# A change to a kernel

A Trainium2 kernel in raw Bass. Each change is traced through the code before it is run; then its result is given, and at the end why.

## The inputs

From the reference program:

~~~python
kernel_name = 'mk_adj_preln_d4_adj_r2_cad9c5'
~~~

The reference program's inputs, by name, type and shape:

~~~text
x: float32 [16, 512, 128]
adj: float32 [512, 512]
L0_gnn_W1: float32 [128, 128]
L0_gnn_b1: float32 [128]
L0_gnn_W2: float32 [128, 128]
L0_gnn_b2: float32 [128]
L1_gnn_Wg0: float32 [128, 128]
L1_gnn_bg0: float32 [128]
L1_gnn_Wg1: float32 [128, 128]
L1_gnn_bg1: float32 [128]
L1_gnn_Wih: float32 [4, 512, 128]
L1_gnn_Whh: float32 [4, 512, 128]
L1_gnn_bih: float32 [4, 512]
L1_gnn_bhh: float32 [4, 512]
L2_gnn_W1: float32 [256, 128]
L2_gnn_b1: float32 [256]
L2_gnn_g1: float32 [256]
L2_gnn_be1: float32 [256]
L2_gnn_W2: float32 [128, 256]
L2_gnn_b2: float32 [128]
L2_gnn_g2: float32 [128]
L2_gnn_be2: float32 [128]
L3_gnn_Wqkv: float32 [128, 384]
L3_gnn_Wo: float32 [128, 128]
~~~

## The kernel

This version passes the check below. Parts that the changes do not touch are left out, as marked.

~~~python
from contextlib import ExitStack, contextmanager
import concourse.bass as bass
from concourse import mybir
F32=mybir.dt.float32
ALU=mybir.AluOpType
ACT=mybir.ActivationFunctionType
AX=mybir.AxisListType
P=128
N=512
NT=N//P
class Steps:
    def __init__(self, sem, base=0):
        self.sem, self.base, self.n = sem, base, 0
    def inc(self, ins):
        self.n += 1
        ins.then_inc(self.sem, 1)
    def at(self):
        return self.base + self.n
def column(ap3, i):
    return ap3[:, :, bass.ds(i, 1)].rearrange("p t o -> p (t o)")
def constants(nc, sem, ident, ones, below, sub):
    filled=sem("filled"); shaped=sem("shaped")
    with nc.Block() as block:
        @block.gpsimd
        def _(pool):
# ... lines 26 to 29 left out
            nc.gpsimd.affine_select(out=below[:],in_=below[:],compare_op=ALU.is_gt,fill=0.0,base=-1,pattern=[[P,NT],[-1,N]],channel_multiplier=1).then_inc(shaped,1)
            nc.gpsimd.affine_select(out=sub[:],in_=sub[:],compare_op=ALU.is_equal,fill=0.0,base=-1,pattern=[[P,NT],[-1,N]],channel_multiplier=1).then_inc(shaped,1)
            pool.wait_ge(shaped,3)
def laplacian(nc, sem, psum, ident, adj_dram, adj, adjT, deg, L):
    with ExitStack() as c:
        sb1=lambda n,s: c.enter_context(nc.sbuf_tensor(n,s,F32))
# ... lines 36 to 38 left out
        with nc.Block() as block:
# ... lines 40 to 55 left out
            def _(act):
                for t in range(NT):
                    act.wait_ge(tr,t+1)
                    nc.scalar.copy(adjT[:,t,:],psum[t][:]).then_inc(copied,1)
                act.wait_ge(step,5+NT)
                nc.scalar.activation(st[:,4,:],st[:,3,:],ACT.Sqrt).then_inc(rt,1)
            @block.vector
            def _(v):
                k=Steps(step)
                def link(ins):
                    k.inc(ins); v.wait_ge(step,k.at())
                v.wait_ge(loaded,16)
                nc.vector.tensor_reduce(st[:,0,:],adj[:],AX.X,ALU.add).then_inc(step,1); k.n+=1
# ... lines 69 to 86 left out
                assert k.n==DIS
# ... lines 88 to 93 left out
                        k.inc(nc.vector.scalar_tensor_tensor(out=b[:,t,t*P:(t+1)*P],in0=ident[:],scalar=st[:,3,t:t+1],in1=b[:,t,t*P:(t+1)*P],op0=ALU.mult,op1=ALU.add))
                v.wait_ge(bc,1)
                link(nc.vector.tensor_copy(row[:],psum[4][:]))
                for t in range(NT):
                    k.inc(nc.vector.scalar_tensor_tensor(out=L[:,t,:],in0=tmp[:,t,:],scalar=st[:,7,t:t+1],in1=row[:],op0=ALU.mult,op1=ALU.mult))
                    k.inc(nc.vector.tensor_tensor(LT[:,t,:],tmp2[:,t,:],row[:],ALU.mult))
                v.wait_ge(step,k.at())
                for t in range(NT):
                    link(nc.vector.scalar_tensor_tensor(out=L[:,t,:],in0=LT[:,t,:],scalar=st[:,7,t:t+1],in1=L[:,t,:],op0=ALU.mult,op1=ALU.add))
                for t in range(NT):
                    link(nc.vector.tensor_scalar(L[:,t,:],L[:,t,:],0.5,None,ALU.mult))
# ... lines 105 to 291 stand in the diff
        blk=sb1("diag_blk",[P,NT,P]); dc=sb1("d_col",[P,NT]); ab=sb1("abs_de",[P,2,N]); mx=sb1("max_de",[P,2]); ki=c.enter_context(nc.sbuf_tensor("k_int",[P,NT],mybir.dt.int32))
        step=sem("diag_step"); bc=sem("diag_bc"); io=sem("diag_iota")
        with nc.Block() as block:
            @block.gpsimd
            def _(pool):
                nc.gpsimd.iota(ki[:],[[P,NT]],base=0,channel_multiplier=1).then_inc(io,1)
            @block.tensor
            def _(pe):
                pe.wait_ge(step,NT+1)
                for t in range(NT):
                    ins=nc.tensor.matmul(psum[0][:,t*P:(t+1)*P],dc[:,t:t+1].broadcast_to([P,P]),ident[:],start=True,stop=True)
                ins.then_inc(bc,1)
            @block.vector
            def _(v):
                k=Steps(step)
                def link(ins):
                    k.inc(ins); v.wait_ge(step,k.at())
                for t in range(NT):
                    k.inc(nc.vector.tensor_tensor(blk[:,t,:],A_cols[:,t,t*P:(t+1)*P],ident[:],ALU.mult))
                v.wait_ge(step,k.at())
                link(nc.vector.tensor_reduce(dc[:],blk[:],AX.X,ALU.add))
                v.wait_ge(io,1)
                k.inc(nc.vector.tensor_copy(k_index[:],ki[:]))
                k.inc(nc.vector.memset(e[:,0:1],0.0))
                k.inc(nc.vector.memset(e[:,N:N+1],0.0))
                link(nc.vector.tensor_scalar(e[:,1:N],esub[:,0:N-1],-1.0,None,ALU.mult))
                v.wait_ge(bc,1)
                link(nc.vector.tensor_copy(d[:],psum[0][:]))
                k.inc(nc.vector.tensor_scalar(neg_d[:],d[:],-1.0,None,ALU.mult))
                link(nc.vector.scalar_tensor_tensor(out=neg_e2[:],in0=e[:],scalar=-1.0,in1=e[:],op0=ALU.mult,op1=ALU.mult))
                k.inc(nc.vector.tensor_scalar(neg_e2[:],neg_e2[:],-E2_MIN,None,ALU.min))
                k.inc(nc.vector.scalar_tensor_tensor(out=ab[:,0,:],in0=d[:],scalar=-1.0,in1=d[:],op0=ALU.mult,op1=ALU.max))
                link(nc.vector.scalar_tensor_tensor(out=ab[:,1,:],in0=e[:,0:N],scalar=-1.0,in1=e[:,0:N],op0=ALU.mult,op1=ALU.max))
                link(nc.vector.tensor_reduce(mx[:],ab[:],AX.X,ALU.max))
                link(nc.vector.scalar_tensor_tensor(out=bound[:],in0=mx[:,1:2],scalar=2.0,in1=mx[:,0:1],op0=ALU.mult,op1=ALU.add))
                link(nc.vector.tensor_scalar(bound[:],bound[:],1.001,1e-20,ALU.mult,ALU.add))
# ... lines 328 to 330 left out
UNROLL=16
LEVELS=5
LANES=1+LEVELS
LEAF=N>>LEVELS
PIVOT=1e-30
E2_MIN=1e-36
def eigenvalues(nc, sem, psum, ident, neg_d, neg_e2, bound, k_index, lam):
    with ExitStack() as c:
        sb1=lambda n,s: c.enter_context(nc.sbuf_tensor(n,s,F32))
# ... lines 340 to 343 left out
        step=sem("sturm_step"); points=sem("points_ready"); xd_ready=sem("x_less_d_ready"); swp=sem("sturm_row"); io=sem("grid_iota"); ready=sem("pivots_ready"); counted=sem("pivots_counted"); flagged=sem("pivots_flagged"); gcount=sem("grid_counted"); gps=sem("grid_ps")
# ... lines 345 to 348 left out
        with nc.Block() as block:
# ... lines 350 to 376 left out
            def _(act):
                def sweep(s):
                    for h in range(HALVES):
                        act.wait_ge(ready,s*HALVES+(h+1))
                        if h>=2: act.wait_ge(counted,s*HALVES+(h-1))
                        nc.scalar.activation(flag[:,h%2],ring[:,h%2].rearrange("p a u k -> p (a u k)"),ACT.Sign,bias=pivot[:,0:1]).then_inc(flagged,1)
# ... lines 383 to 385 left out
            def _(v):
                k=Steps(step)
                def link(ins):
                    k.inc(ins); v.wait_ge(step,k.at())
                def counts(s):
# ... lines 391 to 394 left out
                    for h in range(HALVES):
                        v.wait_ge(xd_ready,s*HALVES+(h+1))
                        for u in range(UNROLL):
                            for op in range(2):
                                for dr in range(2):
                                    a=h*UNROLL+u
                                    slot=u if dr==0 else UNROLL-1-u
                                    if at[dr]: v.wait_ge(swp,at[dr])
                                    R,S=rr[:,dr],ring[:,h%2,dr,slot,:]
# ... lines 404 to 457 left out
def eigenvectors(nc, sem, psum, ident, d, e, lam, Z, Zt):
    with ExitStack() as c:
        sb1=lambda n,s: c.enter_context(nc.sbuf_tensor(n,s,F32))
        LW=LANES*NT
# ... lines 462 to 469 left out
        DEEP=4
        LD=[[psum[2*i+dr][:,0:LEAF*LW] for dr in range(2)] for i in range(DEEP)]
        with nc.Block() as block:
# ... lines 473 to 483 left out
            def _(v):
                k=Steps(step)
                def link(ins):
                    k.inc(ins); v.wait_ge(step,k.at())
# ... lines 488 to 497 left out
                for l in range(1,LANES):
                    h=N>>l; n=(1<<l)-1; m=h//LEAF
                    k.inc(nc.vector.memset(ek[:,h:N:h,l],0.0))
                    cut=ea[:,h:N:h].unsqueeze(2).broadcast_to([P,n,NT])
# ... lines 502 to 540 left out
def vectors_from_factors(nc, sem, psum, ident, d, e, lam, fac, ek, Z, Zt):
    with ExitStack() as c:
        sb1=lambda n,s: c.enter_context(nc.sbuf_tensor(n,s,F32))
# ... lines 544 to 546 left out
        step=sem("vec2_step"); io=sem("vec2_iota"); bc=sem("lam_bc"); sq=sem("norm2_ready"); rt=sem("norm_root"); zt_ready=sem("zt_ready"); zp=sem("z_ps")
        sc=lambda j: s4[:,j,:]
        MN,MXP,NRM,Y,R,INV,ZL,RHO,VU,VAL,ACTV,REM,SGN,T0,T1=range(15)
        with nc.Block() as block:
# ... lines 551 to 572 left out
            def _(v):
                k=Steps(step)
                def link(ins):
                    k.inc(ins); v.wait_ge(step,k.at())
# ... lines 577 to 624 left out
                for l in range(1,LANES):
                    h=N>>l; nb=N//(2*h)
                    sweep(l)
                    C,V_,I=cz[:,:,0:nb],cv[:,:,0:nb],ind[:,:,0:nb]
                    below=lambda b: b[:,:,h-1:N:2*h]
# ... lines 630 to 659 left out
def back_transform(nc, sem, psum, ident, V, tau, U, UT):
    with ExitStack() as c:
        sb1=lambda n,s: c.enter_context(nc.sbuf_tensor(n,s,F32))
# ... lines 663 to 665 left out
        with nc.Block() as block:
# ... lines 667 to 716 left out
            def _(v):
                n=Steps(ps); k=Steps(dv)
                loc=sem("bt_local"); ll=Steps(loc)
                def link(ins):
                    k.inc(ins); v.wait_ge(dv,k.at())
                v.wait_ge(mk,2)
                v.wait_ge(ps,3*NT)
# ... lines 724 to 730 left out
                v.wait_ge(ps,3*NT+1)
                link(nc.vector.tensor_copy(MT[0][:].rearrange("p b c -> p (b c)"),psum[6][:]))
                link(nc.vector.tensor_tensor(TT[0][:],MT[0][:],ident[:].unsqueeze(1).broadcast_to([P,NT,P]),ALU.add))
                for q in range(1,7):
                    o=(q-1)%2
                    v.wait_ge(ps,3*NT+1+2*(q-1)+1)
                    link(nc.vector.tensor_copy(M[1-o][:].rearrange("p b c -> p (b c)"),psum[0][:]))
                    link(nc.vector.tensor_copy(MT[1-o][:].rearrange("p b c -> p (b c)"),psum[1][:]))
                    v.wait_ge(ps,3*NT+1+2*q)
# ... lines 740 to 743 left out
                for x,b in enumerate(reversed(range(NT))):
                    v.wait_ge(ps,p0+3*x+1)
                    link(nc.vector.tensor_copy(W[:],psum[3][:]))
                    v.wait_ge(ps,p0+3*x+2)
                    link(nc.vector.tensor_copy(W2[:],psum[7][:]))
                    v.wait_ge(ps,p0+3*x+3)
                    for t in range(b,NT):
                        ins=nc.vector.tensor_tensor(U[:,t,:],U[:,t,:],psum[t if t<3 else 4][:],ALU.subtract)
                        if t<NT-1: ll.inc(ins); v.wait_ge(loc,ll.at())
                    link(ins)
                for t in range(NT):
                    v.wait_ge(ps,p0+3*NT+t+1)
                    link(nc.vector.tensor_copy(UT[:,t,:],psum[5 if t==3 else t][:]))
def symmetric_eigenvectors(nc, sem, psum, ident, ones, adj_dram, adj, adjT, deg, U, UT):
    with ExitStack() as c:
        def scope():
            stack=c.enter_context(ExitStack())
            return stack, lambda name,shape: stack.enter_context(nc.sbuf_tensor(name,shape,F32))
        _,sb=scope()
        A=UT; V=sb("V",[P,NT,N]); tau=sb("tau",[P,N]); d=sb("d",[P,N]); e=sb("e",[P,N+1]); lam=sb("lam",[P,NT])
        subdiagonal,sb=scope()
        esub=sb("esub",[P,N])
        masks,sb=scope()
# ... lines 767 to 777 stand in the diff
        back_transform(nc,sem,psum,ident,V,tau,U,UT)
B=16
D=128
GROUP=4
EPS=1e-5
MAX_SKIP=4
def batch(ap4, b):
    return ap4[:, :, bass.ds(b, 1), :].rearrange("p t o d -> p t (o d)")
def load_parameters(nc, sem, psum, ident, prm, w):
    with ExitStack() as c:
        sb1=lambda n,s: c.enter_context(nc.sbuf_tensor(n,s,F32))
        rows=sb1("param_rows",[NROWS,P]); lw=[sb1("wih_in",[P,16,P]),sb1("whh_in",[P,16,P])]; w1=sb1("l2w1_in",[P,2,P]); w2=sb1("l2w2_in",[P,2*P])
        ld=sem("param_loaded"); tp=sem("param_ps"); ev=sem("param_done")
        with nc.Block() as block:
            @block.sync
            def _(sp):
                n=0
                def get(dst,src):
                    sp.dma_start(dst,src).then_inc(ld,16)
                for t in range(NT):
                    get(w["X"][:,t],prm["x"][:,t*P:(t+1)*P,:].rearrange("b p d -> p b d"))
                for name,(r,k) in ROWS.items():
                    src=prm[name]
                    src=src.rearrange("a (g j) -> (a g) j",j=P) if len(src.shape)==2 else src.rearrange("(g j) -> g j",j=P)
# ... lines 802 to 826 left out
            def _(v):
                for q in range(8):
                    v.wait_ge(tp,q+1)
                    dst=(w["WihT"],w["WhhT"])[q//4][:,(q%4)*4:(q%4)*4+4,:].rearrange("p g k -> p (g k)")
                    nc.vector.tensor_scalar(dst,psum[q][:],(1.0,0.5)[q//4],None,ALU.mult).then_inc(ev,1)
                v.wait_ge(tp,9)
                nc.vector.tensor_copy(w["cols"][:],psum[0][:,0:NROWS]).then_inc(ev,1)
# ... lines 834 to 837 left out
                nc.vector.tensor_tensor(w["gate_bias"][:,0],w["cols"][:,0:16],w["cols"][:,16:32],ALU.add).then_inc(ev,1)
# ... lines 839 to 841 left out
ROWS={"L1_gnn_bih":(0,16),"L1_gnn_bhh":(16,16),"L0_gnn_b1":(32,1),"L2_gnn_b1":(33,2),"L2_gnn_g1":(35,2),"L2_gnn_be1":(37,2),"L2_gnn_b2":(39,1),"L2_gnn_g2":(40,1),"L2_gnn_be2":(41,1),"L1_gnn_bg0":(42,1)}
NROWS=43
NLOADS=NT+len(ROWS)+4+6+2
def layernorm_relu(nc, sem, tag, X, H):
    with ExitStack() as c:
        sb1=lambda n,s: c.enter_context(nc.sbuf_tensor(n+tag,s,F32))
        bs=sb1("ln_bn",[P,NT,B,6]); st=sb1("ln_stats",[P,8,NT,B])
        stats=sem("ln_stats"+tag); step=sem("ln_step"+tag); vr=sem("ln_var"+tag); rt=sem("ln_root"+tag); co=sem("ln_coef"+tag); ou=sem("ln_out"+tag); last=sem("ln_last"+tag)
        MEAN,DIF,VAR,Y,Q,RS,NB=range(7)
        ACT_T=NT-1
        with nc.Block() as block:
# ... lines 853 to 855 left out
                def link(ins):
                    k.inc(ins); v.wait_ge(step,k.at())
# ... lines 858 to 891 left out
            def _(act):
                def root(t):
# ... lines 894 to 906 left out
def two_layers(nc, sem, tag, psum, H, M1, W1, b1, bias1, W2, b2row, M2, X=None, HT=None):
    with ExitStack() as c:
        sb1=lambda n,s: c.enter_context(nc.sbuf_tensor(n+tag,s,F32))
# ... lines 910 to 913 left out
        AGG,HID,OUT,Y=psum[0:2],psum[2:4],psum[4:6],psum[6:8]
# ... lines 915 to 1002 left out
def lstm_pass(nc, sem, psum, p, HT, WihT, WhhT, gate_bias):
# ... lines 1004 to 1006 left out
    cols=512 if whole else 2*per_batch
# ... lines 1008 to 1017 left out
    with ExitStack() as c:
        sb1=lambda n,s: c.enter_context(nc.sbuf_tensor(n+tag,s,F32))
        gt=sb1("gates",[P,2,4,cols]); C=sb1("cell2",[P,2,cols]); th=sb1("tanh_c",[P,2,cols]); h2=sb1("state2",[P,2,cols]); fa=sb1("forget",[P,2,cols]); ia=sb1("input",[P,2,cols])
        gates_ps=sem("gates_ps"+tag); gates_sb=sem("gates_sb"+tag); cell=sem("cell"+tag); tc=sem("tanh_c"+tag); st=sem("state"+tag); outd=sem("window_out"+tag); loc=sem("lstm_step"+tag)
        I,F_,G,O=range(4)
# ... lines 1023 to 1099 left out
def add_transposed(nc, sem, tag, psum, ident, HT, X, scale=None, bias=None):
    with ExitStack() as c:
        sb1=lambda n,s: c.enter_context(nc.sbuf_tensor(n+tag,s,F32))
# ... lines 1103 to 1131 left out
        sb1=lambda n,s: c.enter_context(nc.sbuf_tensor(n,s,F32))
        st=sb1("gm_stats",[P,6,NT]); row=sb1("gm_row",[P,N]); rs=sb1("gm_rowsum",[P,NT])
        step=sem("gm_step"); rt=sem("gm_root"); ps=sem("gm_ps"); dg=sem("gm_deg")
# ... lines 1135 to 1151 left out
                def link(ins):
                    k.inc(ins); v.wait_ge(step,k.at())
# ... lines 1154 to 1172 left out
def batchnorm_layers(nc, sem, psum, ident, H, HQ, AhT, W1T, W2T, cols, X):
    with ExitStack() as c:
        sb1=lambda n,s: c.enter_context(nc.sbuf_tensor(n,s,F32))
        Pm=sb1("pre1",[P,2,B,N]); st1=sb1("bn_stats1",[P,2,B,6]); st2=sb1("bn_stats2",[P,B,6]); ag=sb1("bn_aggr",[P,3,2]); co=sb1("bn_coef",[P,8,3]); scl=sb1("bn_scale",[P,3]); bia=sb1("bn_bias",[P,3])
        def coefficients(tag, lo, hi, stats):
# ... lines 1178 to 1180 left out
            VAR,Y,R,Z,RS=(co[:,i,lo:hi] for i in range(5))
# ... lines 1182 to 1189 left out
                    def link(ins):
                        k.inc(ins); v.wait_ge(step,k.at())
# ... lines 1192 to 1277 left out
        sb1=lambda n,s: c.enter_context(nc.sbuf_tensor(n,s,F32))
# ... lines 1279 to 1407 left out
def semaphores(nc):
    made=[]
    def sem(name):
        made.append(nc.alloc_semaphore(name=name)); return made[-1]
# ... lines 1412 to 1418 left out
        psum=[c.enter_context(nc.psum_tensor(f"ps{i}",[P,512],F32)) for i in range(8)]
        ident=sb("ident",[P,P]); ones=sb("ones",[P,P]); deg=sb("deg",[P,NT])
# ... lines 1421 to 1423 left out
        w={"X":sb("x",[P,NT,B,D]),"WihT":sb("WihT",[P,16,P]),"WhhT":sb("WhhT",[P,16,P]),"cols":sb("param_cols",[P,NROWS]),"L2W1T":sb("L2W1T",[P,2*P]),"L2W2T":sb("L2W2T",[P,2*P]),"gate_bias":sb("gate_bias",[P,2,16]),
           "L0_gnn_b2":sb("l0b2_row",[P,D]),"L1_gnn_bg1":sb("bg1_row",[P,D])}
        for n in ("L0_gnn_W1","L0_gnn_W2","L1_gnn_Wg0","L1_gnn_Wg1","L3_gnn_Wo"): w[n]=sb(n,[P,P])
        w["L3_gnn_Wqkv"]=sb("Wqkv",[P,3*P])
        parts=ExitStack(); sem=parts.enter_context(semaphores(nc))
        load_parameters(nc,sem,psum,ident,args,w)
        X=w["X"]; H=sb("h",[P,NT,B,D]); cols=w["cols"]
# ... lines 1431 to 1463 left out
~~~

## The check

Each version is built for the chip and then run in the instruction-level simulator with its race detector on. The run must end, and the outputs must be finite and agree with the reference within bounds. A version can fail by a data race, a semaphore race, a deadlock, NaN or inf, wrong values, a read of memory that it has not written, or a refusal by the build. The simulator fills memory that was never written with NaN and refuses most reads of bytes that still belong to an earlier tile. The race detector takes semaphore waits and drains, with what follows from them, as order. Queue order serves between TensorE's matmuls and transposes, except in the row-tile case below; on another engine it does not order a compute instruction's write after an earlier compute instruction's read, whatever the distance. It also counts as data races, when nothing orders them, two engines on one PSUM bank and 32-partition quadrant, reads included; two matmuls from different row tiles of one tiling mode into one bank and quadrant; and two Pool instructions in which different Q7 cores both read or both write the same 16 partitions, the cores being counted from each operand's start partition. A wait on an engine's compute instruction covers its earlier compute instructions. Most reads of SBUF or PSUM bytes last written under another tensor's name are refused, padding included.

## Change 1, to the kernel above

~~~diff
--- before.py
+++ after.py
@@ -105,187 +105,279 @@
                 for t in range(NT):
                     link(nc.vector.tensor_tensor(L[:,t,t*P:(t+1)*P],L[:,t,t*P:(t+1)*P],ident[:],ALU.subtract))
 DIS=6+NT+8
-STEPS=16
-GAPS=((0,2,1,2,1,2,3),(0,3,0,1,1,1,2),(0,3,0,1,1,0,0),(0,1,0,1,0,0,0))
-def tridiagonalise(nc, sem, psum, ident, ones, below, sub, A, V, tau, esub, cols):
+PANEL=8
+DOT_BLOCKS=(NT-1,)
+DELTA=1e-12
+TINY=1e-30
+def panel_block(p): return PANEL*p//P
+def panel_lag(p): return 3 if panel_block(p)<2 else 2
+def version(m):
+    v=0
+    while PANEL*(v+1)+panel_lag(v)<=m: v+=1
+    return v
+def slot(m):
+    return PANEL-1-m%PANEL if m//PANEL%2==0 else PANEL+m%PANEL
+def pending(m):
+    s=[slot(q) for q in range(max(1,PANEL*version(m)),m)]
+    return (min(s),max(s)+1) if s else None
+def copies_of(v):
+    return sum(NT-panel_block(p) for p in range(v))
+def tridiagonalise(nc, sem, psum, ident, ones, below, sub, A0, A1_, V, tau, esub):
     with ExitStack() as c:
         sb1=lambda n,s: c.enter_context(nc.sbuf_tensor(n,s,F32))
-        acol=sb1("next_col",[P,NT]); acol0=sb1("next_col_part",[P,NT]); cn=sb1("A_col",[P,NT]); xp=sb1("x_and_alpha",[P,2,NT]); vc=sb1("v_col",[P,NT]); nvt=sb1("neg_tau_v",[P,NT]); pr=sb1("p_row_col",[P,NT])
-        px=sb1("A_x_col",[P,NT]); pc=sb1("p_col",[P,NT]); ntp=sb1("neg_tau_p",[P,NT]); junk=sb1("products",[P,NT,N]); small=sb1("small_products",[P,5,NT]); nrm=sb1("norm_parts",[P,3]); dots=sb1("dot_parts",[P,2]); s=sb1("refl",[P,16]); has_refl=sb1("has_reflector",[P,N]); mb=sb1("below_cols",[P,NT,STEPS]); ms=sb1("sub_cols",[P,NT,STEPS]); tiny=sb1("tiny",[P,1])
-        x_ready=sem("x_ready"); norm_ps=sem("norm_ps"); xrow_ps=sem("xrow_ps"); s2_ps=sem("s2_ps"); root=sem("root"); col_kept=sem("col_kept"); Acol_ready=sem("Acol_ready"); refl_ready=sem("refl_ready"); kept=sem("refl_kept")
-        Ax_ps=sem("Ax_ps"); dots_ready=sem("dots_ready"); dots_ps=sem("dots_ps"); prow_ps=sem("prow_ps"); a_ready=sem("a_ready"); ds=sem("dve_step"); col_ready=sem("col_ready"); cleared=sem("cleared"); alphas_ready=sem("alphas_ready"); alphas_ps=sem("alphas_ps"); pr_ready=sem("p_row_ready")
-        xc=xp[:,0]
-        NS,PC,KP,XR0,XR1,PR,SP=psum[0:7]
-        XR=(XR0,XR1)
-        Y,R,T2,H,G,A1,N2,T0,NTAU,NTA,NTK,SC=range(12)
-        col=lambda j: s[:,j:j+1]
-        steps_of=lambda b: P if b<NT-1 else P-1
-        def rows_of(dst,src,b):
-            for t in range(b,NT):
-                ins=nc.tensor.transpose(dst[:,t*P:(t+1)*P],src[:,t:t+1].broadcast_to([P,P]),ident[:])
-            return ins
+        SPREAD=32; CW=1+2*SPREAD
+        XG=sb1("x_and_pairs",[P,NT,CW]); prod=sb1("pair_products",[P,NT,2,2*PANEL]); gp=sb1("pair_parts",[P,2,2*PANEL]); cprod=sb1("correction_products",[P,2,NT,4*PANEL]); cor=sb1("correction",[P,2,NT])
+        sq=sb1("small_products",[P,2,NT]); nrm=sb1("norm_part",[P,1]); dp=sb1("dot_part",[P,1]); px=sb1("A_x_col",[P,NT]); YC=sb1("y_and_A_col",[P,NT,2]); xm=sb1("x_below",[P,NT]); xt=sb1("x_scaled",[P,NT]); ym=sb1("y_below",[P,NT]); yq=sb1("y_scaled",[P,NT]); pc=sb1("p_col",[P,NT]); w1=sb1("w_part",[P,NT]); ubh=sb1("half_bu",[P,NT])
+        junk=sb1("products",[P,NT,N]); s=sb1("refl",[P,2,16]); tiny=sb1("tiny",[P,1]); dsub=sb1("delta_sub",[P,NT,N])
+        gta=sb1("pairs_rows",[SPREAD+PANEL,N]); gtb=sb1("pairs_rows_neg",[SPREAD+PANEL,N])
+        x_ready=sem("x_ready"); nrm_ready=sem("norm_part_ready"); gp_ready=sem("pair_parts_ready"); u_ready=sem("u_and_beta_ready"); y_ready=sem("y_and_A_col_ready"); dp_ready=sem("dot_part_ready"); w_ready=sem("w_ready"); ds=sem("dve_step")
+        xrow_ps=sem("xrow_ps"); s2_ps=sem("s2_ps"); sel_ps=sem("alpha_and_rows_ps"); Ax_ps=sem("Ax_ps"); at_ps=sem("y_at_pivot_ps"); dot_ps=sem("x_dot_y_ps"); master=sem("A_in_psum"); gt_ps=sem("pairs_rows_ps"); up_ps=sem("A_updated_ps"); rest_ps=sem("rest_ps")
+        root=sem("root"); ub_ready=sem("bu_ready"); ubh_ready=sem("half_bu_ready"); kept=sem("refl_kept"); gt_copied=sem("pairs_rows_copied"); A_copied=sem("A_copied"); squares=sem("rest_squares")
+        MA=psum[0:4]
+        XR,AT=psum[4],psum[4][:,0:2]
+        GT,PCOL=psum[5],psum[5][:,0:1]
+        NORM,DOTS=psum[6][:,0:CW],(psum[6][:,CW:CW+2],psum[0][:,0:2])
+        ROWS,GDOT=psum[7][:,0:CW],psum[7][:,2*CW:3*CW]
+        by_kind=lambda a: a.rearrange("p (e s) -> p e s",s=SPREAD)
+        A=(A0,A1_)
+        Y,R,H,T2,K_,E1,ES=range(7)
+        A1=7
+        M_,N2_,S_=8,9,10
+        TQ,T0,Q=11,12,13
+        LAST=N-1
+        PANELS=N//PANEL
+        on_pe=({0:2,1:2,2:2,3:3})
+        def tile_rows(b): return slice(b,NT)
         with nc.Block() as block:
             @block.tensor
             def _(pe):
-                pe.wait_ge(cleared,1)
-                rows_of(XR[1],xc,0).then_inc(xrow_ps,1)
-                rows_of(PR,pr,0).then_inc(prow_ps,1)
-                def step(i, u, b):
-                    pe.wait_ge(x_ready,i+1)
-                    nc.tensor.matmul(SP[:,0:1],ones[:],nrm[:,0:1],start=True,stop=True).then_inc(s2_ps,1)
-                    nc.tensor.matmul(NS[:,0:2],ones[:],nrm[:,1:3],start=True,stop=True).then_inc(norm_ps,1)
-                    rows_of(XR[u%2],xc,b).then_inc(xrow_ps,1)
-                    for m in range(NT-2,b-1,-1):
-                        pe.wait_ge(a_ready,i*NT+(NT-1-m))
-                        for t in range(NT-1,m,-1):
-                            ins=nc.tensor.matmul(PC[:,m:m+1],A[:,t,m*P:(m+1)*P],xc[:,t:t+1],start=t==NT-1,stop=t==m+1)
-                    if b<NT-1: ins.then_inc(Ax_ps,1)
-                    pe.wait_ge(dots_ready,i+1)
-                    nc.tensor.matmul(KP[:,0:2],ones[:],dots[:],start=True,stop=True).then_inc(dots_ps,1)
-                    pe.wait_ge(pr_ready,i+1)
-                    rows_of(PR,pr,b).then_inc(prow_ps,1)
-                for b in range(NT):
-                    bodies,rest=divmod(steps_of(b),STEPS)
-                    with pe.Fori(0,bodies) as j:
-                        for u in range(STEPS): step(j*STEPS+(b*P+u),u,b)
-                    for u in range(rest): step(b*P+bodies*STEPS+u,u,b)
-                pe.wait_ge(alphas_ready,1)
-                for t in range(NT):
-                    ins=nc.tensor.matmul(NS[:],ones[:],junk[:,t,:],start=t==0,stop=t==NT-1)
-                ins.then_inc(alphas_ps,1)
+                pe.wait_ge(x_ready,1)
+                for t in range(NT):
+                    nc.tensor.matmul(MA[t][:],ident[:],A0[:,t,:],start=True,stop=True).then_inc(master,1)
+                def transposed(p):
+                    lo=1+PANEL*(p%2)
+                    for t in range(panel_block(p),NT):
+                        for r in (0,SPREAD):
+                            ins=nc.tensor.matmul(GT[r:r+PANEL,t*P:(t+1)*P],XG[:,t,lo+r:lo+r+PANEL],ident[:],start=True,stop=True)
+                    ins.then_inc(gt_ps,1)
+                def updated(p, t):
+                    c0=PANEL*p
+                    pe.wait_ge(gt_copied,4*p+4)
+                    pe.wait_ge(A_copied,copies_of(p))
+                    nc.tensor.matmul(MA[t][:,c0:N],gta[:,t*P:(t+1)*P],gtb[:,c0:N],start=False,stop=True,skip_group_check=True).then_inc(up_ps,1)
+                def update_pieces(m):
+                    p=m//PANEL-1; j=m%PANEL
+                    if p<0 or j>=panel_lag(p): return [],[]
+                    tiles=list(range(panel_block(p),NT))
+                    if j==0: return [],[lambda: transposed(p)]
+                    up=[(lambda t=t: updated(p,t)) for t in tiles]
+                    if panel_lag(p)==2: return [],up
+                    if j==1: return [],up[:-2]
+                    return up[-2:-1],up[-1:]
+                for m in range(1,N):
+                    b=m//P; a=A[version(m)%2]; L=pending(m); hi=1+SPREAD+L[1] if L else 1; DOT=DOTS[b>=2]
+                    at=ident[:,m%P:m%P+1].broadcast_to([P,P])
+                    after_Ax,after_dot=update_pieces(m)
+                    def multiply():
+                        pe.wait_ge(A_copied,copies_of(version(m)))
+                        if m>PANEL: pe.wait_ge(gt_copied,4*((m-1)//PANEL))
+                        for t in range(on_pe[b],NT):
+                            ins=nc.tensor.matmul(PCOL,a[:,t,(NT-1)*P:N],XG[:,t,0:1],start=t==on_pe[b],stop=t==NT-1)
+                        ins.then_inc(Ax_ps,1)
+                    wide=b<NT-1; parts=b not in DOT_BLOCKS
+                    pe.wait_ge(x_ready,m)
+                    if wide:
+                        for t in range(b,NT):
+                            ins=nc.tensor.transpose(XR[:,t*P:(t+1)*P],XG[:,t,0:1].broadcast_to([P,P]),ident[:])
+                        ins.then_inc(xrow_ps,1)
+                    if parts:
+                        pe.wait_ge(nrm_ready,m)
+                        nc.tensor.matmul(NORM[:,0:1],ones[:],nrm[:],start=True,stop=True).then_inc(s2_ps,1)
+                    else:
+                        if L: pe.wait_ge(w_ready,m-1); pe.wait_ge(ub_ready,m-1)
+                        for t in range(b,NT):
+                            ins=nc.tensor.matmul(NORM[:,0:hi],XG[:,t,0:1].broadcast_to([P,P]),XG[:,t,0:hi],start=t==b,stop=t==NT-1)
+                        ins.then_inc(s2_ps,1)
+                    if not wide: multiply()
+                    if parts and L:
+                        pe.wait_ge(gp_ready,m-1)
+                        nc.tensor.matmul(by_kind(GDOT[:,1:CW])[:,:,L[0]:L[1]],ones[:],gp[:,:,L[0]:L[1]],start=True,stop=True)
+                    if L: pe.wait_ge(w_ready,m-1); pe.wait_ge(ub_ready,m-1)
+                    nc.tensor.matmul(ROWS[:,0:hi],at,XG[:,b,0:hi],start=True,stop=True).then_inc(sel_ps,1)
+                    if wide: multiply()
+                    for piece in after_Ax: piece()
+                    pe.wait_ge(y_ready,m)
+                    if not parts:
+                        for t in range(b,NT):
+                            ins=nc.tensor.matmul(DOT,XG[:,t,0:1].broadcast_to([P,P]),YC[:,t,:],start=t==b,stop=t==NT-1)
+                        ins.then_inc(dot_ps,1)
+                    nc.tensor.matmul(AT,at,YC[:,b,:],start=True,stop=True).then_inc(at_ps,1)
+                    if parts:
+                        pe.wait_ge(dp_ready,m)
+                        nc.tensor.matmul(DOT[:,0:1],ones[:],dp[:],start=True,stop=True).then_inc(dot_ps,1)
+                    for piece in after_dot: piece()
+                p=PANELS-1
+                pe.wait_ge(w_ready,LAST); pe.wait_ge(ub_ready,LAST)
+                transposed(p)
+                updated(p,NT-1)
+                for t in range(NT):
+                    pe.wait_ge(squares,t+1)
+                    ins=nc.tensor.matmul(XR[:],ones[:],dsub[:,t,:],start=t==0,stop=t==NT-1)
+                ins.then_inc(rest_ps,1)
             @block.scalar
             def _(act):
-                def keep(i):
-                    act.wait_ge(s2_ps,i+1)
-                    nc.scalar.activation(col(Y),SP[:,0:1],ACT.Sqrt,bias=tiny[:,0:1]).then_inc(root,1)
-                    nc.scalar.copy(column(cols,i),acol[:]).then_inc(col_kept,1)
-                    act.wait_ge(a_ready,i*NT+NT)
-                    nc.scalar.copy(cn[:],column(A,i+1)).then_inc(Acol_ready,1)
-                    act.wait_ge(refl_ready,i+1)
-                    nc.scalar.copy(column(V,i),vc[:]).then_inc(kept,1)
-                    nc.scalar.activation(tau[:,bass.ds(i,1)],col(NTAU),ACT.Copy,scale=-1.0).then_inc(kept,1)
-                    nc.scalar.copy(esub[:,bass.ds(i,1)],col(A1)).then_inc(kept,1)
-                with act.Fori(0,N-1) as i:
-                    keep(i)
-                act.wait_ge(col_ready,N-1)
-                nc.scalar.copy(cols[:,:,N-1],acol[:]).then_inc(col_kept,1)
-                act.wait_ge(col_kept,N); act.wait_ge(kept,3*(N-1))
+                def rows_copied(p):
+                    c0=panel_block(p)*P
+                    act.wait_ge(gt_ps,p+1)
+                    for dst,src in ((0,SPREAD),(SPREAD,0)):
+                        nc.scalar.copy(gta[src:src+PANEL,c0:N],GT[src:src+PANEL,c0:N]).then_inc(gt_copied,1)
+                        nc.scalar.activation(gtb[dst:dst+PANEL,c0:N],GT[src:src+PANEL,c0:N],ACT.Copy,scale=-1.0).then_inc(gt_copied,1)
+                def tile_copied(p, t):
+                    c0=PANEL*(p-p%2)
+                    act.wait_ge(up_ps,copies_of(p)+(t-panel_block(p)+1))
+                    nc.scalar.copy(A[(p+1)%2][:,t,c0:N],MA[t][:,c0:N]).then_inc(A_copied,1)
+                def root_of(m):
+                    act.wait_ge(s2_ps,m)
+                    nc.scalar.activation(s[:,m%2,Y:Y+1],NORM[:,0:1],ACT.Sqrt,bias=tiny[:,0:1]).then_inc(root,1)
+                def pieces(m):
+                    p=m//PANEL-1; j=m%PANEL
+                    if p<0 or j>=panel_lag(p): return [],[]
+                    tiles=list(range(panel_block(p),NT))
+                    if j==0: return [],[lambda: rows_copied(p)]
+                    up=[(lambda t=t: tile_copied(p,t)) for t in tiles]
+                    if panel_lag(p)==2: return [],up
+                    if j==1: return [],up[:-2]
+                    return up[-2:-1],up[-1:]
+                root_of(1)
+                for m in range(1,N):
+                    i=m-1; b=m//P; sl=slice(b,NT); u=m%2; U_=1+slot(m)
+                    first,second=pieces(m)
+                    act.wait_ge(u_ready,m)
+                    nc.scalar.activation(XG[:,sl,U_],V[:,sl,i],ACT.Copy,scale=s[:,u,T0:T0+1]).then_inc(ub_ready,1)
+                    nc.scalar.copy(tau[:,i:i+1],s[:,u,T0:T0+1]).then_inc(kept,1)
+                    nc.scalar.copy(esub[:,i:i+1],s[:,u,S_:S_+1]).then_inc(kept,1)
+                    act.wait_ge(ub_ready,m)
+                    nc.scalar.activation(ubh[:,sl],XG[:,sl,U_],ACT.Copy,scale=-0.5).then_inc(ubh_ready,1)
+                    for piece in first: piece()
+                    if m<LAST: root_of(m+1)
+                    for piece in second: piece()
+                p=PANELS-1
+                rows_copied(p); tile_copied(p,NT-1)
+                act.wait_ge(A_copied,copies_of(PANELS)); act.wait_ge(kept,2*LAST)
             @block.vector
             def _(v):
                 k=Steps(ds)
                 def link(ins):
                     k.inc(ins); v.wait_ge(ds,k.at())
-                for b_ in (pr,xc,nvt,ntp,V[:,:,N-1],tau[:,N-1:N],esub[:,N-1:N]):
-                    k.inc(nc.vector.memset(b_[:],0.0))
-                k.inc(nc.vector.memset(tiny[:],1e-30))
-                nc.vector.tensor_copy(acol[:],A[:,:,0]).then_inc(cleared,1)
-                v.wait_ge(cleared,1); v.wait_ge(xrow_ps,1); v.wait_ge(ds,k.at())
-                ahead=[None]
-                def step(i, u, b):
-                    tiles=list(range(b,NT))
-                    sl=slice(b,NT)
-                    done={NT-1:ahead[0]}
-                    def update(half,t):
-                        a=A[:,t,b*P:(t+1)*P]; w=slice(b*P,(t+1)*P)
-                        if half=="x":
-                            xrow=XR[u%2 if t==NT-1 else 1-u%2]
-                            k.inc(nc.vector.scalar_tensor_tensor(out=a,in0=xrow[:,w],scalar=ntp[:,t:t+1],in1=a,op0=ALU.mult,op1=ALU.add))
-                            done[t]=k.at()
-                        else:
-                            if t==NT-1: v.wait_ge(prow_ps,i+1)
-                            if done[t] is not None: v.wait_ge(ds,done[t])
-                            ins=nc.vector.scalar_tensor_tensor(out=a,in0=PR[:,w],scalar=nvt[:,t:t+1],in1=a,op0=ALU.mult,op1=ALU.add)
-                            ins.then_inc(a_ready,1 if t>b else b+1)
-                    def multiply(t):
-                        if t==NT-1: v.wait_ge(xrow_ps,i+2); v.wait_ge(a_ready,i*NT+NT)
-                        k.inc(nc.vector.tensor_tensor_reduce(out=junk[:,t,b*P:(t+1)*P],in0=XR[u%2][:,b*P:(t+1)*P],in1=A[:,t,b*P:(t+1)*P],scale=1.0,scalar=0.0,op0=ALU.mult,op1=ALU.add,accum_out=px[:,t:t+1]))
-                    n=len(tiles)
-                    xs=[("x",t) for t in tiles[-2::-1]]; ps=[("p",t) for t in reversed(tiles)]
-                    long_ops=xs[:n-2 if n>2 else 1]+ps[:1]+xs[n-2 if n>2 else 1:]+ps[1:]+[("m",t) for t in reversed(tiles)]
-                    at=[0]
-                    def long(count):
-                        for half,t in long_ops[at[0]:at[0]+count]:
-                            multiply(t) if half=="m" else update(half,t)
-                        at[0]+=count
-                    G0,G1,G2,G3,G4,G5,G6=GAPS[b]
-                    long(G0)
-                    v.wait_ge(ds,k.at())
-                    k.inc(nc.vector.tensor_tensor(xc[:],acol[:],mb[:,:,u],ALU.mult))
-                    k.inc(nc.vector.tensor_tensor_reduce(out=xp[:,1],in0=acol[:],in1=ms[:,:,u],scale=1.0,scalar=0.0,op0=ALU.mult,op1=ALU.add,accum_out=nrm[:,1:2]))
-                    v.wait_ge(ds,k.at()-1)
-                    k.inc(nc.vector.tensor_tensor_reduce(out=small[:,1],in0=xc[:],in1=xc[:],scale=1.0,scalar=0.0,op0=ALU.mult,op1=ALU.add,accum_out=nrm[:,2:3]))
-                    v.wait_ge(ds,k.at()-1)
-                    nc.vector.tensor_tensor_reduce(out=small[:,2:4],in0=xp[:],in1=xp[:],scale=1.0,scalar=0.0,op0=ALU.mult,op1=ALU.add,accum_out=nrm[:,0:1]).then_inc(x_ready,1)
-                    long(G1)
-                    ALPHA,REST=NS[:,0:1],NS[:,1:2]
-                    long(G2)
-                    v.wait_ge(root,i+1)
+                k.inc(nc.vector.memset(XG[:],0.0)); k.inc(nc.vector.memset(tiny[:],TINY))
+                for b_ in (V[:],tau[:,N-1:N],esub[:,N-1:N]): k.inc(nc.vector.memset(b_,0.0))
+                k.inc(nc.vector.memset(gta[:],0.0)); k.inc(nc.vector.memset(gtb[:],0.0))
+                link(nc.vector.tensor_scalar(dsub[:],sub[:],DELTA,None,ALU.mult))
+                link(nc.vector.tensor_tensor(xm[:],sub[:,:,0],below[:,:,0],ALU.add))
+                link(nc.vector.tensor_tensor(xm[:],A0[:,:,0],xm[:],ALU.mult))
+                nc.vector.tensor_tensor(XG[:,:,0],xm[:],dsub[:,:,0],ALU.add).then_inc(x_ready,1)
+                last_w=[None]
+                def step(m):
+                    i=m-1; b=m//P; sl=slice(b,NT); NB=NT-b; u=m%2; a=A[version(m)%2]; L=pending(m)
+                    col=lambda j: s[:,u,j:j+1]
+                    x=XG[:,sl,0]; wide=b<NT-1; parts=b not in DOT_BLOCKS
+                    ALPHA=ROWS[:,0:1]; S2=NORM[:,0:1]; DOT=DOTS[b>=2]
+                    n=L[1]-L[0] if L else 0
+                    pairs=lambda: XG[:,sl,1:CW].rearrange("p t (e s) -> p t e s",s=SPREAD)[:,:,:,L[0]:L[1]]
+                    longs=[(t,m,N) for t in range(b,NT-1)]
+                    if on_pe[b]*P>m and b<2: longs.append((NT-1,m,on_pe[b]*P))
+                    part3=len(longs)>NT-1-b
+                    def multiply(count):
+                        for _ in range(min(count,len(longs))):
+                            t,lo,hi=longs.pop(0)
+                            k.inc(nc.vector.tensor_tensor_reduce(out=junk[:,t,lo:hi],in0=XR[:,lo:hi],in1=a[:,t,lo:hi],scale=1.0,scalar=0.0,op0=ALU.mult,op1=ALU.add,accum_out=px[:,t:t+1]))
+                    v.wait_ge(x_ready,m)
+                    if parts:
+                        nc.vector.tensor_tensor_reduce(out=sq[:,0,sl],in0=x,in1=x,scale=1.0,scalar=0.0,op0=ALU.mult,op1=ALU.add,accum_out=nrm[:]).then_inc(nrm_ready,1)
+                        if L:
+                            v.wait_ge(w_ready,m-1); v.wait_ge(ub_ready,m-1)
+                            k.inc(nc.vector.tensor_tensor(prod[:,sl,:,0:n],pairs(),x.unsqueeze(2).unsqueeze(3).broadcast_to([P,NB,2,n]),ALU.mult)); prod_at=k.at()
+                    k.inc(nc.vector.tensor_tensor(xm[:,sl],x,below[:,sl,i],ALU.mult))
+                    if parts and L:
+                        v.wait_ge(ds,prod_at)
+                        nc.vector.tensor_reduce(gp[:,:,L[0]:L[1]],prod[:,sl,:,0:n].rearrange("p t e s -> p e s t"),AX.X,ALU.add).then_inc(gp_ready,1)
+                    if wide:
+                        v.wait_ge(xrow_ps,m); v.wait_ge(A_copied,copies_of(version(m)))
+                        multiply(2)
+                    v.wait_ge(root,m)
                     k.inc(nc.vector.reciprocal(col(R),col(Y))); r_at=k.at()
-                    v.wait_ge(norm_ps,i+1)
+                    v.wait_ge(sel_ps,m)
                     k.inc(nc.vector.tensor_scalar(col(H),ALPHA,0.0,0.5,ALU.is_ge,ALU.subtract))
-                    k.inc(nc.vector.tensor_scalar(col(G),REST,0.0,-1.0,ALU.is_gt,ALU.mult))
-                    v.wait_ge(ds,r_at)
-                    link(nc.vector.scalar_tensor_tensor(out=col(T2),in0=col(R),scalar=SP[:,0:1],in1=col(Y),op0=ALU.mult,op1=ALU.add))
+                    multiply(1)
+                    v.wait_ge(ds,r_at); v.wait_ge(s2_ps,m)
+                    k.inc(nc.vector.scalar_tensor_tensor(out=col(T2),in0=col(R),scalar=S2,in1=col(Y),op0=ALU.mult,op1=ALU.add)); t2_at=k.at()
+                    multiply(4)
+                    def correct():
+                        if not L: return
+                        for q,vals in enumerate((GDOT if parts else NORM,ROWS)):
+                            other=by_kind(vals[:,1:CW])[:,::-1,L[0]:L[1]]
+                            k.inc(nc.vector.tensor_tensor(cprod[:,q,sl,0:2*n].rearrange("p t (e s) -> p t e s",e=2),pairs(),other.unsqueeze(1).broadcast_to([P,NB,2,n]),ALU.mult))
+                    correct(); prod_at=k.at()
+                    v.wait_ge(ds,t2_at)
                     k.inc(nc.vector.scalar_tensor_tensor(out=col(A1),in0=col(T2),scalar=col(H),in1=ALPHA,op0=ALU.mult,op1=ALU.add))
-                    a1_at=k.at()
-                    long(G3)
-                    v.wait_ge(ds,a1_at)
-                    k.inc(nc.vector.scalar_tensor_tensor(out=col(N2),in0=col(T2),scalar=col(H),in1=col(A1),op0=ALU.mult,op1=ALU.mult)); n2_at=k.at()
-                    v.wait_ge(col_kept,i+1)
-                    k.inc(nc.vector.scalar_tensor_tensor(out=vc[:],in0=ms[:,:,u],scalar=col(A1),in1=xc[:],op0=ALU.mult,op1=ALU.add))
-                    long(G4)
-                    v.wait_ge(ds,n2_at)
-                    k.inc(nc.vector.reciprocal(col(T0),col(N2))); t0_at=k.at()
-                    long(G5)
-                    v.wait_ge(ds,t0_at)
-                    nc.vector.tensor_tensor(col(NTAU),col(T0),col(G),ALU.mult).then_inc(refl_ready,1)
-                    long(G6)
-                    assert at[0]==3*n-1
-                    if b<NT-1:
-                        v.wait_ge(Ax_ps,i+1); v.wait_ge(ds,k.at())
-                        k.inc(nc.vector.tensor_tensor(px[:,b:NT-1],px[:,b:NT-1],PC[:,b:NT-1],ALU.add))
-                    v.wait_ge(Acol_ready,i+1); v.wait_ge(ds,k.at())
-                    k.inc(nc.vector.scalar_tensor_tensor(out=pc[:,sl],in0=cn[:,sl],scalar=col(A1),in1=px[:,sl],op0=ALU.mult,op1=ALU.add)); pc_at=k.at()
-                    v.wait_ge(refl_ready,i+1)
-                    k.inc(nc.vector.tensor_tensor(col(NTA),col(NTAU),col(A1),ALU.mult))
-                    v.wait_ge(ds,pc_at)
-                    k.inc(nc.vector.tensor_tensor_reduce(out=small[:,0,sl],in0=pc[:,sl],in1=ms[:,sl,u],scale=1.0,scalar=0.0,op0=ALU.mult,op1=ALU.add,accum_out=dots[:,1:2]))
-                    nc.vector.tensor_tensor_reduce(out=small[:,4,sl],in0=pc[:,sl],in1=vc[:,sl],scale=1.0,scalar=0.0,op0=ALU.mult,op1=ALU.add,accum_out=dots[:,0:1]).then_inc(dots_ready,1)
-                    k.inc(nc.vector.tensor_tensor(ntp[:,sl],pc[:,sl],col(NTAU).broadcast_to([P,NT-b]),ALU.mult)); ntp_at=k.at()
-                    k.inc(nc.vector.tensor_tensor(nvt[:,sl],vc[:,sl],col(NTAU).broadcast_to([P,NT-b]),ALU.mult))
-                    v.wait_ge(ds,ntp_at)
-                    k.inc(nc.vector.scalar_tensor_tensor(out=acol0[:,sl],in0=ntp[:,sl],scalar=col(A1),in1=cn[:,sl],op0=ALU.mult,op1=ALU.add)); acol0_at=k.at()
-                    update("x",NT-1); ahead[0]=k.at()
-                    v.wait_ge(dots_ps,i+1); v.wait_ge(ds,acol0_at)
-                    k.inc(nc.vector.tensor_tensor(col(NTK),col(NTAU),KP[:,0:1],ALU.mult)); ntk_at=k.at()
-                    k.inc(nc.vector.scalar_tensor_tensor(out=col(SC),in0=col(NTA),scalar=KP[:,0:1],in1=KP[:,1:2],op0=ALU.mult,op1=ALU.add)); sc_at=k.at()
-                    v.wait_ge(ds,ntk_at)
-                    nc.vector.scalar_tensor_tensor(out=pr[:,sl],in0=xc[:,sl],scalar=col(NTK),in1=pc[:,sl],op0=ALU.mult,op1=ALU.add).then_inc(pr_ready,1)
-                    v.wait_ge(ds,sc_at)
-                    nc.vector.scalar_tensor_tensor(out=acol[:,sl],in0=nvt[:,sl],scalar=col(SC),in1=acol0[:,sl],op0=ALU.mult,op1=ALU.add).then_inc(col_ready,1)
-                    v.wait_ge(col_ready,i+1)
-                for b in range(NT):
-                    bodies,rest=divmod(steps_of(b),STEPS)
-                    def masks(i,n):
-                        k.inc(nc.vector.tensor_copy(mb[:,:,0:n],below[:,:,bass.ds(i,n)]))
-                        k.inc(nc.vector.tensor_copy(ms[:,:,0:n],sub[:,:,bass.ds(i,n)]))
-                    with v.Fori(0,bodies) as j:
-                        v.sem_clear(ds); k.n=0; ahead[0]=None
-                        masks(j*STEPS+b*P,STEPS)
-                        for u in range(STEPS): step(j*STEPS+(b*P+u),u,b)
-                        v.wait_ge(ds,k.at())
-                    if rest:
-                        v.sem_clear(ds); k.n=0; ahead[0]=None
-                        masks(b*P+bodies*STEPS,rest)
-                        for u in range(rest): step(b*P+bodies*STEPS+u,u,b)
-                        v.wait_ge(ds,k.at())
-                v.wait_ge(col_kept,N); v.wait_ge(kept,3*(N-1))
+                    k.inc(nc.vector.tensor_tensor(col(S_),col(T2),col(H),ALU.mult)); s_at=k.at()
+                    if L:
+                        v.wait_ge(ds,prod_at)
+                        k.inc(nc.vector.tensor_reduce(cor[:,:,sl],cprod[:,:,sl,0:2*n],AX.X,ALU.add)); cor_at=k.at()
+                    v.wait_ge(Ax_ps,m); v.wait_ge(ds,s_at)
+                    if part3:
+                        k.inc(nc.vector.tensor_tensor(px[:,NT-1:NT],px[:,NT-1:NT],PCOL,ALU.add)); cor_at=k.at()
+                    k.inc(nc.vector.tensor_tensor(col(M_),col(A1),S2,ALU.mult))
+                    k.inc(nc.vector.tensor_tensor(col(N2_),col(A1),col(S_),ALU.mult)); den_at=k.at()
+                    v.wait_ge(ds,max(cor_at,s_at) if L or part3 else s_at)
+                    def less(out, in0, t, q):
+                        if L: return nc.vector.tensor_tensor(out,in0,cor[:,q,t],ALU.subtract)
+                        return nc.vector.tensor_copy(out,in0)
+                    cut=NT if part3 else NT-1
+                    if cut>b: k.inc(less(YC[:,b:cut,0],px[:,b:cut],slice(b,cut),0))
+                    if not part3: k.inc(less(YC[:,NT-1:NT,0],PCOL,slice(NT-1,NT),0))
+                    less(YC[:,sl,1],a[:,sl,m],sl,1).then_inc(y_ready,1)
+                    y,cc=YC[:,sl,0],YC[:,sl,1]
+                    v.wait_ge(y_ready,m)
+                    if parts:
+                        nc.vector.tensor_tensor_reduce(out=sq[:,1,sl],in0=x,in1=y,scale=1.0,scalar=0.0,op0=ALU.mult,op1=ALU.add,accum_out=dp[:]).then_inc(dp_ready,1)
+                    v.wait_ge(ds,den_at)
+                    k.inc(nc.vector.reciprocal(s[:,u,TQ:TQ+3],s[:,u,M_:M_+3])); inv_at=k.at()
+                    k.inc(nc.vector.tensor_tensor(ym[:,sl],y,below[:,sl,i],ALU.mult)); ym_at=k.at()
+                    nc.vector.scalar_tensor_tensor(out=V[:,sl,i],in0=sub[:,sl,i],scalar=col(S_),in1=x,op0=ALU.mult,op1=ALU.add).then_inc(u_ready,1)
+                    v.wait_ge(ds,inv_at)
+                    k.inc(nc.vector.tensor_tensor(xt[:,sl],xm[:,sl],col(TQ).broadcast_to([P,NB]),ALU.mult))
+                    v.wait_ge(ds,ym_at)
+                    k.inc(nc.vector.scalar_tensor_tensor(out=yq[:,sl],in0=ym[:,sl],scalar=col(Q),in1=dsub[:,sl,m],op0=ALU.mult,op1=ALU.subtract)); yq_at=k.at()
+                    k.inc(nc.vector.scalar_tensor_tensor(out=pc[:,sl],in0=cc,scalar=col(S_),in1=y,op0=ALU.mult,op1=ALU.add)); pc_at=k.at()
+                    D2,C1=AT[:,0:1],AT[:,1:2]
+                    v.wait_ge(at_ps,m)
+                    k.inc(nc.vector.scalar_tensor_tensor(out=col(E1),in0=col(S_),scalar=C1,in1=D2,op0=ALU.mult,op1=ALU.add)); e1_at=k.at()
+                    v.wait_ge(dot_ps,m)
+                    k.inc(nc.vector.scalar_tensor_tensor(out=col(K_),in0=col(S_),scalar=D2,in1=DOT[:,0:1],op0=ALU.mult,op1=ALU.add)); k_at=k.at()
+                    v.wait_ge(ds,e1_at)
+                    k.inc(nc.vector.tensor_tensor(col(ES),col(E1),col(S_),ALU.mult)); es_at=k.at()
+                    v.wait_ge(ds,k_at)
+                    if m<LAST:
+                        nc.vector.scalar_tensor_tensor(out=XG[:,sl,0],in0=xt[:,sl],scalar=col(K_),in1=yq[:,sl],op0=ALU.mult,op1=ALU.subtract).then_inc(x_ready,1)
+                    v.wait_ge(ds,es_at); v.wait_ge(ubh_ready,m)
+                    link(nc.vector.scalar_tensor_tensor(out=w1[:,sl],in0=ubh[:,sl],scalar=col(ES),in1=pc[:,sl],op0=ALU.mult,op1=ALU.add))
+                    nc.vector.scalar_tensor_tensor(out=XG[:,sl,1+SPREAD+slot(m)],in0=ubh[:,sl],scalar=col(K_),in1=w1[:,sl],op0=ALU.mult,op1=ALU.add).then_inc(w_ready,1)
+                for m in range(1,N):
+                    if m%64==0: v.wait_ge(ds,k.at()); v.sem_clear(ds); k.n=0
+                    step(m)
+                v.wait_ge(A_copied,copies_of(PANELS)); v.wait_ge(kept,2*LAST); v.wait_ge(ds,k.at())
                 v.sem_clear(ds); k.n=0
-                nc.vector.tensor_tensor(junk[:],cols[:],sub[:],ALU.mult).then_inc(alphas_ready,1)
-                link(nc.vector.tensor_scalar(has_refl[:],tau[:],0.0,None,ALU.is_gt))
-                link(nc.vector.tensor_tensor(esub[:],esub[:],has_refl[:],ALU.mult))
-                v.wait_ge(alphas_ps,1)
-                link(nc.vector.tensor_tensor(esub[:],esub[:],NS[:],ALU.subtract))
+                rest=junk[:,0]
+                for t in range(NT):
+                    link(nc.vector.tensor_tensor(dsub[:,t],below[:,t],V[:,t],ALU.mult))
+                    nc.vector.tensor_tensor(dsub[:,t],dsub[:,t],dsub[:,t],ALU.mult).then_inc(squares,1)
+                v.wait_ge(rest_ps,1)
+                link(nc.vector.tensor_scalar(rest,XR[:],0.0,None,ALU.is_gt))
+                link(nc.vector.tensor_tensor(tau[:],tau[:],rest,ALU.mult))
+                link(nc.vector.tensor_scalar(rest,rest,2.0,-1.0,ALU.mult,ALU.add))
+                link(nc.vector.tensor_tensor(esub[:],esub[:],rest,ALU.mult))
+                link(nc.vector.tensor_tensor(esub[:,1:N],esub[:,1:N],rest[:,0:N-1],ALU.mult))
 def diagonal_rows(nc, sem, psum, ident, A_cols, esub, d, e, neg_d, neg_e2, bound, k_index):
     with ExitStack() as c:
         sb1=lambda n,s: c.enter_context(nc.sbuf_tensor(n,s,F32))
@@ -767,11 +859,11 @@
         below=sb("below",[P,NT,N]); sub=sb("sub",[P,NT,N])
         constants(nc,sem,ident,ones,below,sub)
         laplacian(nc,sem,psum,ident,adj_dram,adj,adjT,deg,A)
-        tridiagonalise(nc,sem,psum,ident,ones,below,sub,A,V,tau,esub,U)
+        tridiagonalise(nc,sem,psum,ident,ones,below,sub,A,U,V,tau,esub)
         masks.close()
         tables,sb=scope()
         neg_d=sb("neg_d",[P,N]); neg_e2=sb("neg_e2",[P,N+1]); bound=sb("bound",[P,1]); eigen_index=sb("eigen_index",[P,NT])
-        diagonal_rows(nc,sem,psum,ident,U,esub,d,e,neg_d,neg_e2,bound,eigen_index)
+        diagonal_rows(nc,sem,psum,ident,A,esub,d,e,neg_d,neg_e2,bound,eigen_index)
         eigenvalues(nc,sem,psum,ident,neg_d,neg_e2,bound,eigen_index,lam)
         tables.close(); subdiagonal.close()
         eigenvectors(nc,sem,psum,ident,d,e,lam,U,UT)
~~~

### Trace

1. The hunks, in order.
 - Constants: `STEPS` and `GAPS` go; `PANEL=8`, `DOT_BLOCKS=(3,)`, `panel_lag`, `version`, `slot`, `pending`, `copies_of` come in.
 - Storage of `tridiagonalise`: XG [P,4,65], prod, cprod, YC, gta/gtb [40,512], dsub, s [P,2,16], 25 semaphores. The master matrix sits in banks 0-3, XR/AT in 4, GT/PCOL in 5, NORM and the early DOT in 6, ROWS/GDOT in 7, the late DOT in bank 0.
 - Tensor queue: Python-unrolled loop over m=1..511 with panel updates.
 - Scalar queue: roots, βu, tau/esub, copies of GT and MA.
 - Vector queue: the step, then the sign repair.
 - Callers: U becomes `A1_`; `diagonal_rows` reads A instead of U.

2. Panel arithmetic. p<32 has lag 3, so version becomes 1 at m=11, 2 at m=19. Pending at m=10 is q=1..9: slots 6..0 and 8,9, without 7. The range 0..10 includes slot 7, which `memset(XG[:],0.0)` zeroed. At m=18, panel 1 holds 8..15 and panel 2 holds 7,6: the range 6..16 is contiguous. The width is at most 10 of 16 in prod, and 20 of 32 in cprod. Ranges close.

3. Mathematics. S=T2·H is ±‖x‖, A1=α+S, T0=1/(A1·S), which is 2/vᵀv. K+ES = xᵀy+2S·y_m+S²·c_m = uᵀAu, and w = p−β/2(uᵀp)u. The next column uses He=−x/S, giving x·K/(A1·S2)−y/S, which is `xt*K-yq`; yq carries −dsub. Does `reciprocal(s[:,u,TQ:TQ+3],s[:,u,M_:M_+3])` line up? 8→11, 9→12, 10→13: yes.

4. Stale rows. w has nonzero rows below index m in its tile. Do they spoil the saved diagonal? Every diagonal change contains u_j, and u_j=0 for j<m. Later products use x, zero there. No.

5. Product split. For b=0 and 1, the tensor engine sums t=2,3 for block 3, and the vector long `(NT-1,m,256)` adds the rest; part3 joins them. For b=2 `on_pe` is 2 and 256>m is false, so PCOL is complete alone. For b=3 only t=3 is summed. `multiply(2)`, `(1)`, `(4)` drain at most four longs. `part3` is fixed before popping.

6. Bank 4. Can AT overwrite XR under the vector reads? AT waits `y_ready,m`, after every long in vector order, and a wait covers earlier instructions. The next XR waits x_ready(m+1), after E1 and K read AT.

7. Bank 5. At m=8 `transposed(0)` writes GT after y_ready(8), so the PCOL reads are done. At m=9 multiply waits gt_copied≥4·(8//8)=4, exactly panel 0's four copies, before PCOL is rewritten. At m=16 it waits 4·(15//8)=4; at m=17, 8. The four scalar reads of GT are inside those counts. Output at partition 32 with 8 columns is a legal column tile by the Trainium skill's tensor page, which wants output starts at 0/32/64/96.

8. Bank 6. Scalar reads NORM, vector reads S2 and tensor writes DOT. `v.wait_ge(root,m)` puts the scalar read before the vector read; DOT waits y_ready/dp_ready, later than S2's last read in M_. The next NORM waits x_ready(m+1), after `DOT[:,0:1]` is read. For b=3 correct() also reads NORM after root.

9. Bank 7. GDOT and ROWS precede sel_ps; vector reads follow `v.wait_ge(sel_ps,m)`. The next GDOT follows x_ready(m+1). These are single matmuls, so bits cleared by start=True lose nothing.

10. Banks 0-3. The PSUM page of the Trainium skill says first_mm clears bits over the bank and quadrants written. The initial identity matmul covers all 512 columns and sets the bits; `start=False` then adds. Does DOT in bank 0 break tile 0? Tile 0 is last updated for p=15 at m=130 or before; DOT moves there at m=256. `updated` waits `copies_of(p)`, so no scalar copy is reading when the bank is rewritten.

11. Double-buffered A. Panel 0 writes `A1_[:,t,0:512]` for all four tiles before version 1 at m=11: U is fully written before its first read. Panel 1 copies into A0 from column c0=0, panel 3 from 16, panel 63 from 496. Pairs of panels never straddle a block (16 panels each), so A0 ends with each diagonal entry, and `A_copied,copies_of(64)` is awaited. In b=3 vector has no A_copied wait of its own, but `Ax_ps` follows tensor's.

12. Deadlock. For m=10 (j=2), scalar's `first` needs up_ps of tile 2, issued by tensor after Ax, before y_ready. `second` runs after root(11), needing s2_ps(11); tensor issues that before multiply(11), which waits for the copies. Vector issues nrm before its A_copied wait. In b=3, NORM needs only w_ready/ub_ready of m−1, and ub_ready precedes the scalar pieces. At the end tensor runs panel 63, scalar rows_copied(63), then four `squares`. No cycle.

13. Counts. nrm_ready, dp_ready and xrow_ps advance on every m up to 383 and are not awaited later. gp_ready starts at m=2 and is awaited as m−1. gt_copied ends at 256; kept at 1022. ds is cleared after `v.wait_ge(ds,k.at())`, and only vector uses it.

14. Same-engine reuse on vector. xm, xt and yq are read before x_ready(m+1), which the next step awaits. cor, px and cprod are read before y_ready, awaited in the same step. w1 and K are read by the w_ready instruction; s alternates by m%2 and w1 is next written after y_ready(m+1). `prod` and `pairs()` wait w_ready and ub_ready of m−1. In b=3 that is inherited through sel_ps.

15. Cross-engine reuse. ubh is rewritten after u_ready(m), later than the previous w. T0 is read by scalar before root(m+1), and overwritten at m+2. XG slot(m) is written after sel_ps, so ROWS has finished; panel halves alternate, and transposed(p) precedes the next Ax_ps, long before the half is reused. gta is overwritten only after gt_ps(p+1), behind all updates of the previous panel in tensor order.

16. Legality. E1 has tensor input D2 in PSUM and a pointer scalar C1, which does not count as a second PSUM tensor input. `less` and correct() each use one PSUM tensor. Patterns have three free dims at most, with a −1 step in `[:,::-1]`; whether the builder's slice takes it is not printed, but the encoding has steps. gta rows 8-31 and gtb's are zeroed before use, so K=40 reads no unwritten bytes.

17. Sign repair. esub holds S; with rest=1 it stays S, and e=−esub. With rest=0 the reflector was applied but is dropped from tau, so column j and j+1 both flip; the two multiplies do that. Column 510 has nothing below, so rest is 0 as needed. DELTA and TINY keep S near 1e-12, M near 2e-36, finite. The added `sub` and `below` reads precede masks.close().

18. Space. About 8 KiB for dsub, 4 KiB for gta/gtb and 3 KiB of small buffers are added, some 2.5 KiB removed. The total cannot be formed because allocation lines are left out; batchnorm's 64 KiB `pre1` suggests room outside this scope.

19. Weighing. No step ends in a fault. The riskiest access is the GT/PCOL sharing of bank 5, closed by `pe.wait_ge(gt_copied,4*((m-1)//PANEL))`. Remaining doubts are rounding in the look-ahead recurrence and unseen allocation. The forecast is a pass.

Verdict before the run: it passes the check (chance of passing: 77 in 100).

### Result

The version passed the check. It also gave the right result on a Trainium2 chip.

## Why change 1 passed

A near version read memory that it had not written, or went out of bounds:

~~~text
RuntimeError: Attempt to read data for sbuf tensor V (id: 13) accessed memory that's partially uninitialized
~~~

From that version to this one (the hunks that bear on the fault; 8 others are left out):

~~~diff
--- before.py
+++ after.py
@@ -265,8 +271,9 @@
                     k.inc(ins); v.wait_ge(ds,k.at())
                 k.inc(nc.vector.memset(XG[:],0.0)); k.inc(nc.vector.memset(tiny[:],TINY))
-                for b_ in (V[:,:,N-1],tau[:,N-1:N],esub[:,N-1:N]): k.inc(nc.vector.memset(b_,0.0))
+                for b_ in (V[:],tau[:,N-1:N],esub[:,N-1:N]): k.inc(nc.vector.memset(b_,0.0))
                 k.inc(nc.vector.memset(gta[:],0.0)); k.inc(nc.vector.memset(gtb[:],0.0))
                 link(nc.vector.tensor_scalar(dsub[:],sub[:],DELTA,None,ALU.mult))
-                link(nc.vector.tensor_tensor(xm[:],A0[:,:,0],below[:,:,0],ALU.mult))
+                link(nc.vector.tensor_tensor(xm[:],sub[:,:,0],below[:,:,0],ALU.add))
+                link(nc.vector.tensor_tensor(xm[:],A0[:,:,0],xm[:],ALU.mult))
                 nc.vector.tensor_tensor(XG[:,:,0],xm[:],dsub[:,:,0],ALU.add).then_inc(x_ready,1)
                 last_w=[None]
@@ -333,9 +340,9 @@
                     y,cc=YC[:,sl,0],YC[:,sl,1]
                     v.wait_ge(y_ready,m)
-                    if wide:
+                    if parts:
                         nc.vector.tensor_tensor_reduce(out=sq[:,1,sl],in0=x,in1=y,scale=1.0,scalar=0.0,op0=ALU.mult,op1=ALU.add,accum_out=dp[:]).then_inc(dp_ready,1)
                     v.wait_ge(ds,den_at)
                     k.inc(nc.vector.reciprocal(s[:,u,TQ:TQ+3],s[:,u,M_:M_+3])); inv_at=k.at()
-                    k.inc(nc.vector.tensor_tensor(ym[:,sl],y,below[:,sl,m],ALU.mult)); ym_at=k.at()
+                    k.inc(nc.vector.tensor_tensor(ym[:,sl],y,below[:,sl,i],ALU.mult)); ym_at=k.at()
                     nc.vector.scalar_tensor_tensor(out=V[:,sl,i],in0=sub[:,sl,i],scalar=col(S_),in1=x,op0=ALU.mult,op1=ALU.add).then_inc(u_ready,1)
                     v.wait_ge(ds,inv_at)
@@ -364,6 +371,5 @@
                 rest=junk[:,0]
                 for t in range(NT):
-                    link(nc.vector.tensor_tensor(dsub[:,t],below[:,t],sub[:,t],ALU.subtract))
-                    link(nc.vector.tensor_tensor(dsub[:,t],dsub[:,t],V[:,t],ALU.mult))
+                    link(nc.vector.tensor_tensor(dsub[:,t],below[:,t],V[:,t],ALU.mult))
                     nc.vector.tensor_tensor(dsub[:,t],dsub[:,t],dsub[:,t],ALU.mult).then_inc(squares,1)
                 v.wait_ge(rest_ps,1)
~~~

The easiest place to break is the sign repair at the end. Its t=0 trip, `nc.vector.tensor_tensor(dsub[:,t],below[:,t],V[:,t],ALU.mult)`, reads all 512 columns of that tile of V. The steps do not write them all: `V[:,sl,i]` uses `sl=slice(b,NT)`, with b=m//P and i=m-1. From m=128 on, tile 0 is skipped, so columns 127 to 510 of that tile (384 columns) get no value from any step. Tile 1 misses columns 255 to 510 and tile 2 columns 383 to 510. The mask cannot help, because the multiplication reads its operand first.

The line that keeps it right is `for b_ in (V[:],tau[:,N-1:N],esub[:,N-1:N])`: the memset writes all of V before the first step.

The near version cleared only `V[:,:,N-1]` and had the same partial writes. Its loop multiplied `dsub[:,t]` by `V[:,t]`. The message names V and says "partially uninitialized", which fits tile 0 with columns 0 to 126 and 511 written. The reading instruction is not named, so that it is this product is likely. The deciding rule comes from the check: memory that was never written must as a rule not be read.

The trace in hindsight. The pass was forecast for sound reasons about banks, counts and panel slots; step 7's waits 4, 4 and 8 at m=9, 16 and 17 recount correctly, as do step 13's 256 and 1022. The real near-miss was passed over: step 17 followed the sign repair without asking who wrote the V tiles below b, and step 16 checked only gta and gtb for unwritten bytes. Step 19 ranked bank 5 as riskiest and left V unmentioned. Step 18 rested on left-out allocations, and step 16 left open whether the slice takes `[:,::-1]`; the pass settles both for this build. The correct result settles the rounding doubt for this check's inputs.

To carry over. When a loop writes a shrinking range of tiles and a later instruction reads the whole buffer, check that the tiles the loop skips were initialised; a mask multiplied in afterwards does not remove the read.
